# Scan phase: gate loads, SiLU and gate products rescheduled over the scalar and pool engines, with fewer pool pairs in three trips

A Trainium2 kernel in raw Bass, reviewed for correctness before it was run.

## The reference

~~~python
import numpy as np
import jax
import jax.numpy as jnp
def _softmax(x, axis=-1):
    return jax.nn.softmax(x, axis=axis)
def _gelu(x):
    return jax.nn.gelu(x, approximate=True)
def _silu(x):
    return jax.nn.silu(x)
def _sigmoid(x):
    return jax.nn.sigmoid(x)
def _layernorm(x, axis=-1, eps=1e-05):
    m = jnp.mean(x, axis=axis, keepdims=True)
    v = jnp.var(x, axis=axis, keepdims=True)
    return (x - m) / jnp.sqrt(v + eps)
def _scatter_add(tgt, idx, src, axis=0):
    return tgt.at[idx].add(src)
def _segment_sum(src, seg, n):
    return jax.ops.segment_sum(src, seg, n)
kernel_name = 'mk_decoder_postln_d1_seqx_r4_838ca9'
def setup_inputs(seed: int=0):
    np.random.seed(seed)
    _w = jnp.asarray
    def _rec_inputs():
        import jax
        import jax.numpy as jnp
        _rk = jax.random.key(seed)
        x = -0.0005207 + 1.001 * jax.random.normal(jax.random.fold_in(_rk, 1), (2, 512, 1024), jnp.float32)
        _lenS = 512 - jax.random.randint(jax.random.fold_in(_rk, 7), (2,), 0, max(1, 512 // 4) + 1, jnp.int32)
        _lenS2 = 1024 - jax.random.randint(jax.random.fold_in(_rk, 8), (2,), 0, max(1, 1024 // 4) + 1, jnp.int32)
        _ctx_4096P = jax.random.normal(jax.random.fold_in(_rk, 11), (2, 16, 1024), jnp.float32)
        _ctx_4096c = jax.random.dirichlet(jax.random.fold_in(_rk, 511), 0.3 * jnp.ones((16,), jnp.float32), (2, 1024))
        _ctx_4096t = jnp.einsum('bsk,bkd->bsd', _ctx_4096c, _ctx_4096P)
        _ctx_4096t = _ctx_4096t * jax.lax.rsqrt(jnp.mean(jnp.square(_ctx_4096t)) + 1e-12) * 0.953939
        ctx_4096 = -0.00010331 + 0.999899 * (_ctx_4096t + 0.3 * jax.random.normal(jax.random.fold_in(_rk, 611), (2, 1024, 1024), jnp.float32))
        return (x, ctx_4096)
    x, ctx_4096 = _rec_inputs()
    def _L0_attn_setup():
        import jax, jax.numpy as jnp
        import numpy as np
        from jax import lax
        H = 1024
        DIN = 2048
        N = 16
        K = 4
        R = 64
        B_SZ = 2
        L = 512
        EPS = 1e-06
        def rmsnorm(x, w):
            return x * lax.rsqrt(jnp.mean(x * x, axis=-1, keepdims=True) + EPS) * w
        def _selective_scan(x, dt, A, Bm, Cm):
            xT = jnp.transpose(x, (2, 0, 1))
            dtT = jnp.transpose(dt, (2, 0, 1))
            BT = jnp.transpose(Bm, (2, 0, 1))
            CT = jnp.transpose(Cm, (2, 0, 1))
            def step(h, inp):
                x_t, dt_t, B_t, C_t = inp
                dA = jnp.exp(dt_t[..., None] * A)
                dBx = dt_t[..., None] * B_t[:, None, :] * x_t[..., None]
                h = dA * h + dBx
                y = jnp.einsum('bdn,bn->bd', h, C_t)
                return (h, y)
            h0 = jnp.zeros((x.shape[0], x.shape[1], A.shape[1]), dtype=x.dtype)
            _, ys = lax.scan(step, h0, (xT, dtT, BT, CT))
            return jnp.transpose(ys, (1, 2, 0))
        key = jax.random.key(seed)
        ks = jax.random.split(key, 8)
        hidden_states = jax.random.normal(ks[0], (B_SZ, L, H), dtype=jnp.float32)
        s = 0.02
        in_proj_w = jax.random.normal(ks[1], (H, 2 * DIN), dtype=jnp.float32) * s
        conv_w = jax.random.normal(ks[2], (DIN, K), dtype=jnp.float32) * 0.2
        conv_b = jax.random.normal(ks[3], (DIN,), dtype=jnp.float32) * 0.02
        x_proj_w = jax.random.normal(ks[4], (R + 2 * N, DIN), dtype=jnp.float32) * s
        dt_proj_w = jax.random.normal(ks[5], (DIN, R), dtype=jnp.float32) * s
        dt_bias = jax.random.normal(ks[6], (DIN,), dtype=jnp.float32) * 0.5 - 4.0
        A_log = jnp.log(jnp.broadcast_to(jnp.arange(1, N + 1, dtype=jnp.float32)[None, :], (DIN, N)))
        D_param = jnp.ones((DIN,), dtype=jnp.float32)
        out_proj_w = jax.random.normal(ks[7], (H, DIN), dtype=jnp.float32) * s
        dt_ln_w = jnp.ones((R,), dtype=jnp.float32)
        B_ln_w = jnp.ones((N,), dtype=jnp.float32)
        C_ln_w = jnp.ones((N,), dtype=jnp.float32)
        return dict(hidden_states=hidden_states, in_proj_w=in_proj_w, conv_w=conv_w, conv_b=conv_b, x_proj_w=x_proj_w, dt_proj_w=dt_proj_w, dt_bias=dt_bias, A_log=A_log, D_param=D_param, out_proj_w=out_proj_w, dt_ln_w=dt_ln_w, B_ln_w=B_ln_w, C_ln_w=C_ln_w)
    _L0_attn_all = _L0_attn_setup()
    _L0_attn_in = {k: v for k, v in _L0_attn_all.items() if k in ('in_proj_w', 'conv_w', 'conv_b', 'x_proj_w', 'dt_proj_w', 'dt_bias', 'A_log', 'D_param', 'out_proj_w', 'dt_ln_w', 'B_ln_w', 'C_ln_w')}
    del _L0_attn_all
    def _L0_xattn_setup():
        import jax, jax.numpy as jnp
        import numpy as np
        B, Q, D = (8, 64, 1024)
        CTX = 1024
        H, KV, HD = (16, 4, 96)
        G = H // KV
        key = jax.random.key(seed)
        ks = jax.random.split(key, 6)
        s = 0.02
        return {'latents': jax.random.normal(ks[0], (B, Q, D), jnp.float32), 'context': jax.random.normal(ks[1], (B, CTX, D), jnp.float32), 'Wq': jax.random.normal(ks[2], (H * HD, D), jnp.float32) * s, 'Wk': jax.random.normal(ks[3], (KV * HD, D), jnp.float32) * s, 'Wv': jax.random.normal(ks[4], (KV * HD, D), jnp.float32) * s, 'Wo': jax.random.normal(ks[5], (D, H * HD), jnp.float32) * s}
    _L0_xattn_all = _L0_xattn_setup()
    _L0_xattn_in = {k: v for k, v in _L0_xattn_all.items() if k in ('Wq', 'Wk', 'Wv', 'Wo')}
    del _L0_xattn_all
    def _L0_ffn_setup():
        import jax, jax.numpy as jnp
        import numpy as np
        BS = 128
        FP8_MAX = 448.0
        def act_quant(x):
            T, K = x.shape
            xb = x.reshape(T, K // BS, BS)
            amax = jnp.max(jnp.abs(xb), axis=-1)
            scale = amax / FP8_MAX + 1e-12
            xq = (xb / scale[:, :, None]).reshape(T, K)
            return (xq, scale)
        def linear_dsv3(x, wq, w_scale):
            T, K = x.shape
            N = wq.shape[0]
            xq, xs = act_quant(x)
            xdq = (xq.reshape(T, K // BS, BS) * xs[:, :, None]).reshape(T, K)
            wdq = (wq.reshape(N // BS, BS, K // BS, BS) * w_scale[:, None, :, None]).reshape(N, K)
            return xdq @ wdq.T
        key = jax.random.key(seed)
        ks = jax.random.split(key, 4)
        DIM, INTER = (1024, 3584)
        def make_qweight(k, n, m):
            w = jax.random.normal(k, (n, m), dtype=jnp.float32) * 0.02
            wb = w.reshape(n // BS, BS, m // BS, BS)
            amax = jnp.max(jnp.abs(wb), axis=(1, 3))
            scale = amax / FP8_MAX + 1e-12
            wq = (wb / scale[:, None, :, None]).reshape(n, m)
            return (wq, scale)
        x = jax.random.normal(ks[0], (2, 256, DIM), dtype=jnp.float32)
        w1, w1_scale = make_qweight(ks[1], INTER, DIM)
        w3, w3_scale = make_qweight(ks[2], INTER, DIM)
        w2, w2_scale = make_qweight(ks[3], DIM, INTER)
        return {'x': x, 'w1': w1, 'w1_scale': w1_scale, 'w3': w3, 'w3_scale': w3_scale, 'w2': w2, 'w2_scale': w2_scale}
    _L0_ffn_all = _L0_ffn_setup()
    _L0_ffn_in = {k: v for k, v in _L0_ffn_all.items() if k in ('w1', 'w1_scale', 'w3', 'w3_scale', 'w2', 'w2_scale')}
    del _L0_ffn_all
    return {'x': x, 'ctx_4096': ctx_4096, 'L0_attn_in_proj_w': _L0_attn_in['in_proj_w'], 'L0_attn_conv_w': _L0_attn_in['conv_w'], 'L0_attn_conv_b': _L0_attn_in['conv_b'], 'L0_attn_x_proj_w': _L0_attn_in['x_proj_w'], 'L0_attn_dt_proj_w': _L0_attn_in['dt_proj_w'], 'L0_attn_dt_bias': _L0_attn_in['dt_bias'], 'L0_attn_A_log': _L0_attn_in['A_log'], 'L0_attn_D_param': _L0_attn_in['D_param'], 'L0_attn_out_proj_w': _L0_attn_in['out_proj_w'], 'L0_attn_dt_ln_w': _L0_attn_in['dt_ln_w'], 'L0_attn_B_ln_w': _L0_attn_in['B_ln_w'], 'L0_attn_C_ln_w': _L0_attn_in['C_ln_w'], 'L0_xattn_Wq': _L0_xattn_in['Wq'], 'L0_xattn_Wk': _L0_xattn_in['Wk'], 'L0_xattn_Wv': _L0_xattn_in['Wv'], 'L0_xattn_Wo': _L0_xattn_in['Wo'], 'L0_ffn_w1': _L0_ffn_in['w1'], 'L0_ffn_w1_scale': _L0_ffn_in['w1_scale'], 'L0_ffn_w3': _L0_ffn_in['w3'], 'L0_ffn_w3_scale': _L0_ffn_in['w3_scale'], 'L0_ffn_w2': _L0_ffn_in['w2'], 'L0_ffn_w2_scale': _L0_ffn_in['w2_scale']}
def reference(x, ctx_4096, L0_attn_in_proj_w, L0_attn_conv_w, L0_attn_conv_b, L0_attn_x_proj_w, L0_attn_dt_proj_w, L0_attn_dt_bias, L0_attn_A_log, L0_attn_D_param, L0_attn_out_proj_w, L0_attn_dt_ln_w, L0_attn_B_ln_w, L0_attn_C_ln_w, L0_xattn_Wq, L0_xattn_Wk, L0_xattn_Wv, L0_xattn_Wo, L0_ffn_w1, L0_ffn_w1_scale, L0_ffn_w3, L0_ffn_w3_scale, L0_ffn_w2, L0_ffn_w2_scale):
    import jax
    import jax.numpy as jnp
    def _L0_attn_ref(hidden_states, in_proj_w, conv_w, conv_b, x_proj_w, dt_proj_w, dt_bias, A_log, D_param, out_proj_w, dt_ln_w, B_ln_w, C_ln_w):
        import jax, jax.numpy as jnp
        import numpy as np
        from jax import lax
        H = 1024
        DIN = 2048
        N = 16
        K = 4
        R = 64
        B_SZ = 2
        L = 512
        EPS = 1e-06
        def rmsnorm(x, w):
            return x * lax.rsqrt(jnp.mean(x * x, axis=-1, keepdims=True) + EPS) * w
        def _selective_scan(x, dt, A, Bm, Cm):
            xT = jnp.transpose(x, (2, 0, 1))
            dtT = jnp.transpose(dt, (2, 0, 1))
            BT = jnp.transpose(Bm, (2, 0, 1))
            CT = jnp.transpose(Cm, (2, 0, 1))
            def step(h, inp):
                x_t, dt_t, B_t, C_t = inp
                dA = jnp.exp(dt_t[..., None] * A)
                dBx = dt_t[..., None] * B_t[:, None, :] * x_t[..., None]
                h = dA * h + dBx
                y = jnp.einsum('bdn,bn->bd', h, C_t)
                return (h, y)
            h0 = jnp.zeros((x.shape[0], x.shape[1], A.shape[1]), dtype=x.dtype)
            _, ys = lax.scan(step, h0, (xT, dtT, BT, CT))
            return jnp.transpose(ys, (1, 2, 0))
        proj = hidden_states @ in_proj_w
        x, z = jnp.split(proj, 2, axis=-1)
        x = jnp.transpose(x, (0, 2, 1))
        z = jnp.transpose(z, (0, 2, 1))
        Lq = x.shape[-1]
        xp = jnp.pad(x, ((0, 0), (0, 0), (K - 1, 0)))
        xc = conv_b[None, :, None]
        for k in range(K):
            xc = xc + conv_w[None, :, k:k + 1] * xp[:, :, k:k + Lq]
        xc = jax.nn.silu(xc)
        ssm_p = jnp.einsum('bdl,ed->ble', xc, x_proj_w)
        dt_r = rmsnorm(ssm_p[..., :R], dt_ln_w)
        Bm = rmsnorm(ssm_p[..., R:R + N], B_ln_w)
        Cm = rmsnorm(ssm_p[..., R + N:], C_ln_w)
        dt = jnp.einsum('blr,dr->bdl', dt_r, dt_proj_w)
        dt = jax.nn.softplus(dt + dt_bias[None, :, None])
        A = -jnp.exp(A_log)
        Bm = jnp.transpose(Bm, (0, 2, 1))
        Cm = jnp.transpose(Cm, (0, 2, 1))
        ys = _selective_scan(xc, dt, A, Bm, Cm)
        y = (ys + D_param[None, :, None] * xc) * jax.nn.silu(z)
        return jnp.einsum('bdl,hd->blh', y, out_proj_w)
    def _L0_xattn_ref(latents, context, Wq, Wk, Wv, Wo):
        import jax, jax.numpy as jnp
        import numpy as np
        B, Q, D = (8, 64, 1024)
        CTX = 1024
        H, KV, HD = (16, 4, 96)
        G = H // KV
        b, q_len, _ = latents.shape
        hidden = jnp.concatenate([context, latents], axis=1)
        s_len = hidden.shape[1]
        q = (latents @ Wq.T).reshape(b, q_len, H, HD)
        k = (hidden @ Wk.T).reshape(b, s_len, KV, HD)
        v = (hidden @ Wv.T).reshape(b, s_len, KV, HD)
        q = q.transpose(0, 2, 1, 3).reshape(b, KV, G, q_len, HD)
        k = k.transpose(0, 2, 1, 3)
        v = v.transpose(0, 2, 1, 3)
        scale = 1.0 / jnp.sqrt(jnp.asarray(HD, q.dtype))
        scores = jnp.einsum('bkgqd,bksd->bkgqs', q, k) * scale
        attn = jax.nn.softmax(scores.astype(jnp.float32), axis=-1).astype(q.dtype)
        out = jnp.einsum('bkgqs,bksd->bkgqd', attn, v)
        out = out.reshape(b, H, q_len, HD).transpose(0, 2, 1, 3).reshape(b, q_len, H * HD)
        return out @ Wo.T
    def _L0_ffn_ref(x, w1, w1_scale, w3, w3_scale, w2, w2_scale):
        import jax, jax.numpy as jnp
        import numpy as np
        BS = 128
        FP8_MAX = 448.0
        def act_quant(x):
            T, K = x.shape
            xb = x.reshape(T, K // BS, BS)
            amax = jnp.max(jnp.abs(xb), axis=-1)
            scale = amax / FP8_MAX + 1e-12
            xq = (xb / scale[:, :, None]).reshape(T, K)
            return (xq, scale)
        def linear_dsv3(x, wq, w_scale):
            T, K = x.shape
            N = wq.shape[0]
            xq, xs = act_quant(x)
            xdq = (xq.reshape(T, K // BS, BS) * xs[:, :, None]).reshape(T, K)
            wdq = (wq.reshape(N // BS, BS, K // BS, BS) * w_scale[:, None, :, None]).reshape(N, K)
            return xdq @ wdq.T
        B, S, D = x.shape
        xf = x.reshape(-1, D)
        g = linear_dsv3(xf, w1, w1_scale)
        u = linear_dsv3(xf, w3, w3_scale)
        h = jax.nn.silu(g) * u
        y = linear_dsv3(h, w2, w2_scale)
        return y.reshape(B, S, D)
    x = _layernorm(x + _L0_attn_ref(x, L0_attn_in_proj_w, L0_attn_conv_w, L0_attn_conv_b, L0_attn_x_proj_w, L0_attn_dt_proj_w, L0_attn_dt_bias, L0_attn_A_log, L0_attn_D_param, L0_attn_out_proj_w, L0_attn_dt_ln_w, L0_attn_B_ln_w, L0_attn_C_ln_w), axis=-1)
    x = _layernorm(x + _L0_xattn_ref(x, ctx_4096, L0_xattn_Wq, L0_xattn_Wk, L0_xattn_Wv, L0_xattn_Wo), axis=-1)
    x = _layernorm(x + _L0_ffn_ref(x, L0_ffn_w1, L0_ffn_w1_scale, L0_ffn_w3, L0_ffn_w3_scale, L0_ffn_w2, L0_ffn_w2_scale), axis=-1)
    return x
_drawn_inputs = setup_inputs
def setup_inputs(seed=0):
    import zlib
    import numpy as np
    out = dict(_drawn_inputs(seed))
    spreads = {'L0_attn_D_param': (1.0, 0.6),
     'L0_attn_dt_ln_w': (1.0, 0.6),
     'L0_attn_B_ln_w': (1.0, 0.6),
     'L0_attn_C_ln_w': (1.0, 0.6)}
    factors = {'L0_attn_conv_b': 8.0,
     'L0_attn_x_proj_w': 4.076,
     'L0_attn_dt_proj_w': 8.0,
     'L0_attn_dt_bias': 8.0,
     'L0_attn_A_log': 7.41,
     'L0_ffn_w1_scale': 2.839}
    for name, (base, spread) in spreads.items():
        noise = np.random.default_rng([zlib.crc32(name.encode()), seed]).standard_normal(out[name].shape)
        drawn = base * np.exp(spread * noise) if base else spread * noise
        out[name] = jnp.asarray(drawn.astype(out[name].dtype))
    for name, factor in factors.items():
        out[name] = (out[name] * factor).astype(out[name].dtype)
    return out
~~~

## The kernel before

This version passed the check below.

Parts that the change does not touch are left out, as marked.

~~~python
from collections import namedtuple
from collections import namedtuple
from contextlib import ExitStack
import numpy as np
import concourse.bass as bass
from concourse import mybir
F32 = mybir.dt.float32
F32R = mybir.dt.float32r
ALU = mybir.AluOpType
ACT = mybir.ActivationFunctionType
AX_X = mybir.AxisListType.X
P = 128
B, L, H = 2, 512, 1024
TOK = B * L
HT = H // P
DIN, NS, R, KC = 2048, 16, 64, 4
IT = DIN // P
E = R + 2 * NS
ZN = IT - 2
CTX = 1024
NH, KV, HD = 16, 4, 96
G = NH // KV
S = CTX + L
ST = S // P
QT = L // P
FF = 3584
FT = FF // P
RMS_EPS, LN_EPS = 1e-6, 1e-5
BASE = 16640
TOP = 229344
class Phase:
    def __init__(self, nc):
        self.nc, self.banks, self.sems = nc, ExitStack(), []
    def bank(self, name, shape):
        return self.banks.enter_context(self.nc.psum_tensor(name, shape, F32))
    def sem(self, name):
        self.sems.append(self.nc.alloc_semaphore(name))
        return self.sems[-1]
    def release(self):
# ... lines 40 to 46 left out
        for s in self.sems:
            self.nc.release_semaphore(s)
# ... lines 49 to 69 left out
def mamba_in(nc, res, d, ps_all, scan):
# ... lines 71 to 73 left out
    NT = 2 * IT - ZN
    ND = 4
# ... lines 76 to 108 left out
    w_ld = [sem(f"w_ld{s}") for s in range(2)]
    z_st = [sem(f"z_st{s}") for s in range(2)]
    xc_st = sem("xc_st")
    par_ld, bc_st = sem("par_ld"), sem("bc_st")
# ... lines 113 to 127 left out
    XP_LAST = IT + 1
    xc4 = xc[:].rearrange("p (b i) l -> p b i l", b=B)
    z, dt, u, xc_out = (d[n].rearrange("(b i) p l -> i p b l", b=B) for n in ("z", "dt", "u", "xc"))
    def sync(sp):
# ... lines 132 to 134 left out
        def store_gate(m, s):
            sp.wait_ge(left, m + 2)
            sp.dma_start(z[m - IT], xz[s][:, :, KC - 1:]).then_inc(z_st[s], 16)
        def store_conv(m):
            sp.wait_ge(xc_done, m + 1)
# ... lines 140 to 179 left out
    def scalar(act):
# ... lines 181 to 183 left out
        def next_w(m, s):
            act.wait_ge(main_done, m)
            split_w(1 - s, 16 * (m // 2 + 1 + s))
        def gate(m, s):
            act.wait_ge(main_done, m + 1)
            nc.scalar.activation(xz[s][:, :, KC - 1:], ps[s], ACT.Copy).then_inc(left, 1)
# ... lines 190 to 211 left out
        nc.scalar.activation(sq, ps_xp, ACT.Square).then_inc(sq_done, 1)
        gate(IT, 0)
        act.wait_ge(ms_done, 1)
        nc.scalar.activation(rms, ps_ms, ACT.Sqrt, bias=eps[:, 0:1]).then_inc(rms_done, 1)
        gate(IT + 1, 1)
        def exponentials(i):
            act.wait_ge(dt_mm, i + 1)
# ... lines 219 to 223 left out
        def logarithm(i):
# ... lines 225 to 227 left out
            nc.scalar.activation(ll[i % ND][:], ee[i % ND][:], ACT.Ln, bias=1.0).then_inc(l_done, 1)
        for group in ([0], *([i, i + 1] for i in range(1, IT - 1, 2)), [IT - 1]):
            for i in group:
                exponentials(i)
            for i in group:
                logarithm(i)
            for it in range(2):
                if group[0] == 4 * it + 5:
                    act.wait_ge(dt_st[it], 16)
                    scan.load_dt(act, it)
                if group[0] == 4 * it + 7:
                    for s in range(2):
                        act.wait_ge(z_st[s], 16 * (NT - IT) // 2)
                    act.wait_ge(u_st[it], 16)
                    scan.load_u(act, it)
    def vector(dve):
# ... lines 244 to 259 left out
        with dve.Fori(0, IT // 2) as j:
            for s in range(2):
# ... lines 262 to 271 left out
                for t in range(1, KC):
                    a, o = (acc, pre) if t % 2 else (pre, acc)
                    dve.wait_ge(conv_step, 4 * m + t)
                    nc.vector.scalar_tensor_tensor(o[s][:], xz[s][:, :, t:t + L], cw[:, m, t:t + 1], a[s][:],
# ... lines 276 to 321 left out
    def tensor(pe):
        def main(m, s, between=None, at=0):
            pe.wait_ge(w_lo_done, m + 1)
            pe.wait_ge(left, m)
            for k in range(HT):
                pe.wait_ge(x_lo_done, k + 1)
                if between is not None and k == at:
                    between()
                for b in range(B):
# ... lines 331 to 370 left out
def mamba_scan(nc, res, d, ps_all):
    def sem(n):
        return res.sem("scan_" + n)
    NIT = B * IT
    CG = 4
    CW = P // CG
    NB = NS // CG
    NK = NS // 2
    NP = NK * NIT
    SL, SG, SA = 4, 4, 3
    NSUM = NP // 2
    KW = KV * HD
    KF = KW // P
    TOKS = 256
    NCH = B * CTX // TOKS
    CV = TOKS // P
    NZ = B * ZN
    PLAN = [[("k", 0, 8), ("v", 0, 8), ("k", 1, 8), ("v", 1, 8), ("k", 2, 8)]]
    for c in range(1, NCH):
        PLAN.append([("k", KF * c, 8), ("v", CV * c, 8), ("k", KF * c + 1, 8), ("z", 2 * c - 2, 4),
                     ("v", CV * c + 1, 8), ("k", KF * c + 2, 8), ("z", 2 * c - 1, 4)])
    PLAN.append([("z", q, 4) for q in range(ZN, NZ)])
    PLAN.append([("o", m, 4 if m < 4 else 6) for m in range(HT)])
    UNITS, ENDS, slot = {}, {}, 2
    for kind, q, step in (unit for group in PLAN for unit in group):
        steps = IT if kind == "o" else HT
        for k in range(0, steps, step):
            UNITS[slot] = (kind, q, range(k, min(k + step, steps)))
            ENDS[kind, q] = slot
            slot += 1
    assert slot <= NSUM
    KV_END = max(ENDS["k", KF * NCH - 1], ENDS["v", CV * NCH - 1])
    GI = KV_END // NB + 1
    GN = 4
    ZC = 2
    def at(k):
        return Arena(nc, "scan", BASE + 1024 * k)
    late = TOP - 4 * B * IT * L
    wk, wv = at(0)("wk", [P, HT, KW]), at(12)("wv", [P, HT, KW])
    cx = [at(24)("cx0", [P, HT, TOKS]), Arena(nc, "scan", at(112).at + 64)("cx1", [P, HT, TOKS])]
    ya = at(0)("ya", [P, IT, L])
    zs = Arena(nc, "scan", at(112).at + 64)("zs", [P, GN, L])
    wc = [at(121 + 8 * i)(f"wc{i}", [P, IT, P]) for i in range(2)]
    b_bc, c_bc = ([at(k + 8 * row)(f"{n}{b}", [P, NB, L]) for b, k in enumerate((121, 32))] for row, n in enumerate(("b_bc", "c_bc")))
    wz = [at(48 + 4 * s)(f"wz{s}", [P, HT, P]) for s in range(ZC)]
    dt = [at((72, 56)[s])(f"dt{s}", [P, CG, L]) for s in range(2)]
    u = [at((80, 88)[s])(f"u{s}", [P, CG, L]) for s in range(2)]
    small = at(64)
    kb = [small(f"kb{s}", [P, TOKS]) for s in range(2)]
    vb = [small(f"vb{s}", [P, KW]) for s in range(2)]
    dbx_at = Arena(nc, "scan", at(96).at + 64)
    dbx = [dbx_at(f"dbx{s}", [P, 2 * L]) for s in range(SL)]
    par = Arena(nc, "scan", late - 6 * 1024)
    a_neg, a_exp = par("a_neg", [P, IT, NS]), par("a_exp", [P, IT, NS])
    d_p, ident, sel = par("d_p", [P, IT]), par("ident", [P, P]), par("sel", [P, CW])
    d_diag = [par(f"d_diag{s}", [P, P]) for s in range(2)]
# ... lines 427 to 437 left out
    c_ld = [sem(f"c_ld{b}") for b in range(B)]
    dt_ld = [sem(f"dt_ld{s}") for s in range(2)]
    u_ld = [sem(f"u_ld{s}") for s in range(2)]
    y_st = [sem(f"y_st{s}") for s in range(2)]
    a_exp_done, a_done, diag_done = sem("a_exp_done"), sem("a_done"), sem("diag_done")
    a_ready, dbx_ready, epi_done = sem("a_ready"), sem("dbx_ready"), sem("epi_done")
    scanned = sem("scanned")
    g_ready, g_pool = sem("g_ready"), sem("g_pool")
    summed = sem("summed")
    wk_ld, k_mm, kb_done = sem("wk_ld"), sem("k_mm"), sem("kb_done")
    cx_ld = [sem(f"cx_ld{i}") for i in range(2)]
    ya_ld, zs_ld, zs_done, ya_done = sem("ya_ld"), sem("zs_ld"), sem("zs_done"), sem("ya_done")
    wc_ld, o_mm = [sem(f"wc_ld{i}") for i in range(2)], sem("o_mm")
    k_st = [sem(f"k_st{s}") for s in range(2)]
    wv_ld, v_mm, vb_done = sem("wv_ld"), sem("v_mm"), sem("vb_done")
    v_st = [sem(f"v_st{s}") for s in range(2)]
    x_ld, z_mm, zb_done, xs_done = sem("x_ld"), sem("z_mm"), sem("zb_done"), sem("xs_done")
    xs_ld = [sem(f"xs_ld{s}") for s in range(2)]
    wz_ld = [sem(f"wz_ld{s}") for s in range(ZC)]
    z_st = [sem(f"z_st{s}") for s in range(2)]
    BY_POOL = (0, NK // 2)
    BEHIND = SL - 1
    EARLY = 3
    def by_pool(n):
        return n % NK in BY_POOL
    def dve_pairs(n):
        return sum(not by_pool(i) for i in range(n))
    def pool_pairs(n):
        return sum(by_pool(i) for i in range(n))
    def drains(n):
        return [unit for unit, end in ENDS.items() if 2 * end + (7 if unit[0] == "v" else 6) == n]
    def load_spread(sp, tile, src, done):
        for a in range(CG):
            sp.dma_start(tile[a * CW:(a + 1) * CW], src.rearrange("(c d) l -> d c l", c=CG)).then_inc(done, 16)
    def load_rows(sp, b):
        for tile, row, done in ((b_bc[b], 0, b_ld[b]), (c_bc[b], NS, c_ld[b])):
            for a in range(CG):
                r = row + NB * a
                sp.dma_start(tile[a * CW:(a + 1) * CW], d["bc"][b, r:r + NB].partition_broadcast(CW)).then_inc(done, 16)
    def load_parameters(sp):
        sp.dma_start(a_exp[:], d["a_log"]).then_inc(par_ld, 16)
        sp.dma_start(d_p[:], d["d_param"]).then_inc(par_ld, 16)
        sp.dma_start(ident[:], d["ident"]).then_inc(par_ld, 16)
        sp.dma_start(sel[:], d["sel"]).then_inc(par_ld, 16)
    def load_dt(sp, it):
        load_spread(sp, dt[it % 2], d["dt"][it], dt_ld[it % 2])
# ... lines 484 to 489 left out
    def load_wz(eng, q):
        eng.dma_start(wz[q % ZC][:], d["w_in"][2 * IT - ZN + q % ZN]).then_inc(wz_ld[q % ZC], 16)
    def load_wc(eng, m):
        eng.dma_start(wc[m % 2][:], d["w_out_t"][m]).then_inc(wc_ld[m % 2], 16)
    def product(pool, n):
        it, k = divmod(n, NK)
        b = it // IT
        if k == 0:
            pool.wait_ge(u_ld[it % 2], 16 * CG * (it // 2 + 1))
            pool.wait_ge(b_ld[b], 16 * CG)
        if n >= SL:
            pool.wait_ge(scanned, n - SL + 1)
        c = 2 * (k % 2)
        nc.gpsimd.tensor_tensor(dbx[n % SL][:].rearrange("p (h l) -> p h l", h=2), u[it % 2][:, c:c + 2],
                                b_bc[b][:, k // 2].unsqueeze(1).to_broadcast([P, 2, L]),
                                ALU.mult).then_inc(dbx_ready, 1)
    def sync(sp, before, free_early):
        def store(it):
            sp.wait_ge(epi_done, it + 1)
            sp.dma_start(d["y"][it], yb[it % 2][:]).then_inc(y_st[it % 2], 16)
        def load_gated(g):
            if g:
                sp.wait_ge(ya_done, GN * g)
            c = slice(GN * g, GN * (g + 1))
            sp.dma_start(ya[:, c], d["y"][c].rearrange("i p l -> p i l")).then_inc(ya_ld, 16)
            sp.dma_start(zs[:], d["z"][c].rearrange("i p l -> p i l")).then_inc(zs_ld, 16)
        sp.wait_ge(before.dt_done, IT)
        load_xs(sp, 1)
        sp.dma_start(wk[:], d["w_k"]).then_inc(wk_ld, 16)
        load_chunk(sp, 0)
        sp.dma_start(wv[:], d["w_v"]).then_inc(wv_ld, 16)
        load_chunk(sp, 1)
        for it in range(NIT):
            if it:
                store(it - 1)
            if it == 1:
                for k in range(HT):
                    sp.dma_start(x[:, k], d["x_t"][k]).then_inc(x_ld, 16)
                for q in range(ZC):
                    load_wz(sp, q)
            if it == 4:
                free_early()
                load_rows(sp, 1)
            if it + 2 < NIT:
                sp.wait_ge(a_ready, 3 * NK * (it + 1))
                load_dt(sp, it + 2)
                sp.wait_ge(dbx_ready, NK * (it + 1))
                load_u(sp, it + 2)
                sp.wait_ge(xs_done, it + 1)
                load_xs(sp, it + 2)
            if it == GI:
                for i in range(2):
                    sp.wait_ge(y_st[i], 16 * IT // 2)
                    sp.wait_ge(z_st[i], 16 * ZN // 2)
                sp.wait_ge(k_mm, KF * NCH)
                sp.wait_ge(v_mm, CV * NCH)
            if GI <= it < GI + IT // GN:
                load_gated(it - GI)
            if it == GI + 1:
                sp.wait_ge(dbx_ready, NP // B)
                sp.wait_ge(g_ready, dve_pairs(NP // B))
                sp.wait_ge(g_pool, pool_pairs(NP // B))
                for m in range(2):
                    load_wc(sp, m)
        store(NIT - 1)
        for s in range(2):
            sp.wait_ge(y_st[s], 16 * NIT // 2)
            sp.wait_ge(k_st[s], 16 * KF * NCH // 2)
            sp.wait_ge(v_st[s], 16 * CV * NCH // 2)
            sp.wait_ge(z_st[s], 16 * (NZ + HT) // 2)
    def scalar(act, before):
        def diagonal(it):
            nc.scalar.activation(d_diag[it % 2][:], ident[:], ACT.Copy, scale=d_p[:, it % IT:it % IT + 1]).then_inc(diag_done, 1)
        def store_keys(q):
            c, i = divmod(q, KF)
            b, at = divmod(c * TOKS, CTX)
            act.wait_ge(k_mm, q + 1)
            act.wait_ge(k_st[q % 2], 16 * (q // 2))
# ... lines 568 to 570 left out
        def store_values(q):
            b, at = divmod(q, CTX // P)
            act.wait_ge(v_mm, q + 1)
            act.wait_ge(v_st[q % 2], 16 * (q // 2))
            nc.scalar.activation(vb[q % 2][:], ps_x[:, 0:KW], ACT.Copy).then_inc(vb_done, 1)
            act.wait_ge(vb_done, q + 1)
            act.dma_start(d["v"][b, :, :, at].rearrange("g p d -> p g d"),
                          vb[q % 2][:].rearrange("p (g d) -> p g d", g=KV)).then_inc(v_st[q % 2], 16)
        def store_z(i, of):
            act.wait_ge(z_st[i % 2], 16 * (i // 2))
            nc.scalar.activation(zb[i % 2][:], ps_x, ACT.Copy).then_inc(zb_done, 1)
            act.wait_ge(zb_done, i + 1)
            act.dma_start(of, zb[i % 2][:]).then_inc(z_st[i % 2], 16)
        def copy_gate(q):
            b, m = divmod(q, ZN)
            act.wait_ge(z_mm, q + 1)
            store_z(q, d["z"][b * IT + IT - ZN + m])
            if q + ZC < NZ:
                load_wz(act, q + ZC)
        def copy_out_product(m):
            act.wait_ge(o_mm, m + 1)
            store_z(NZ + m, d["o"][m])
            if m + 2 < HT:
                load_wc(act, m + 2)
        def silu(g):
            act.wait_ge(zs_ld, 16 * (g + 1))
            nc.scalar.activation(zs[:], zs[:], ACT.Silu).then_inc(zs_done, 1)
        def after(it):
            act.wait_ge(summed, CG * NB * (it + 1))
            act.wait_ge(y_st[it % 2], 16 * (it // 2))
            nc.scalar.activation(yb[it % 2][:], ps_y, ACT.Copy).then_inc(epi_done, 1)
        copy_out = {"z": copy_gate, "k": store_keys, "v": store_values, "o": copy_out_product}
        def free_a(n):
            if by_pool(n):
                act.wait_ge(scanned, n + 1)
            else:
                act.wait_ge(g_ready, dve_pairs(n) + 1)
        act.wait_ge(par_ld, 16 * 4)
        nc.scalar.activation(a_exp[:], a_exp[:], ACT.Exp).then_inc(a_exp_done, 1)
        act.wait_ge(a_exp_done, 1)
        nc.scalar.activation(a_neg[:], a_exp[:], ACT.Copy, scale=-1.0).then_inc(a_done, 1)
        act.wait_ge(a_done, 1)
        diagonal(0)
        for n in range(NP):
            it, k = divmod(n, NK)
            if k == 0:
                act.wait_ge(dt_ld[it % 2], 16 * CG * (it // 2 + 1))
            if k == 3 and it:
                after(it - 1)
            for kind, q in drains(n):
                copy_out[kind](q)
                if kind == "k" and q % KF == KF - 1 and q // KF + 2 < NCH:
                    load_chunk(act, q // KF + 2)
            if k == 5 and GI < it <= GI + IT // GN:
                silu(it - GI - 1)
            if k == 6 and it + 1 < NIT:
                act.wait_ge(summed, CG * NB * it + CG)
                diagonal(it + 1)
            if n >= SA:
                free_a(n - SA)
            else:
                act.wait_ge(before.r_done, IT - 2 + n)
            at = ps_a[n % SA]
            for h in range(2):
                c = 2 * (k % 2) + h
                e = 2 * k + h
                nc.scalar.activation(at[:, h * L + h:(h + 1) * L], dt[it % 2][:, c, h:L], ACT.Exp,
                                     scale=a_neg[:, it % IT, e:e + 1]).then_inc(a_ready, 1)
            nc.scalar.activation(at[:, L:L + 1], ident[:, 0:1], ACT.Copy, scale=0.0).then_inc(a_ready, 1)
        for n in range(NP, NP + 8):
            for kind, q in drains(n):
                copy_out[kind](q)
        after(NIT - 1)
    def vector(dve):
        def times_c(n):
            dve.wait_ge(scanned, n + 1)
            if n >= SG:
                dve.wait_ge(summed, CG * ((n - SG) // 2 + 1))
            nc.vector.tensor_tensor(g[n % SG][:].rearrange("p (h l) -> p h l", h=2),
                                    ps_a[n % SA].rearrange("p (h l) -> p h l", h=2),
                                    c_bc[n // (NP // B)][:, n % NK // 2].unsqueeze(1).to_broadcast([P, 2, L]),
                                    ALU.mult).then_inc(g_ready, 1)
        for n in range(NP):
            dve.wait_ge(dbx_ready, n + 1)
            dve.wait_ge(a_ready, 3 * n + 3)
            if by_pool(n) and n >= SG:
                dve.wait_ge(summed, CG * ((n - SG) // 2 + 1))
            out = g[n % SG] if by_pool(n) else ps_a[n % SA]
            nc.vector.tensor_tensor_scan(out[:], ps_a[n % SA], dbx[n % SL][:], 0.0, ALU.mult, ALU.add).then_inc(scanned, 1)
            if n and not by_pool(n - 1):
                if n % (NP // B) == 2:
                    dve.wait_ge(c_ld[n // (NP // B)], 16 * CG)
                times_c(n - 1)
        times_c(NP - 1)
    def gpsimd(pool):
        def times_c(n):
            v = g[n % SG][:].rearrange("p (h l) -> p h l", h=2)
            b = n // (NP // B)
            pool.wait_ge(c_ld[b], 16 * CG)
            pool.wait_ge(scanned, n + 1)
            nc.gpsimd.tensor_tensor(v, v, c_bc[b][:, n % NK // 2].unsqueeze(1).to_broadcast([P, 2, L]),
                                    ALU.mult).then_inc(g_pool, 1)
        def gate(i):
            pool.wait_ge(ya_ld, 16 * (i // GN + 1))
            pool.wait_ge(zs_done, i // GN + 1)
            nc.gpsimd.tensor_tensor(ya[:, i], ya[:, i], zs[:, i % GN], ALU.mult).then_inc(ya_done, 1)
        for n in range(NP):
            if n >= EARLY:
                product(pool, n)
            if n >= BEHIND and by_pool(n - BEHIND):
                times_c(n - BEHIND)
            group, k = divmod(n - NK * (GI + 2), NK)
            if 0 <= group < IT // GN and k % 2:
                gate(GN * group + k // 2)
    def tensor(pe, before):
        def wait_product(n):
            if by_pool(n):
                pe.wait_ge(g_pool, pool_pairs(n) + 1)
            else:
                pe.wait_ge(g_ready, dve_pairs(n) + 1)
        def free_x(kind, q):
            done = {o: sum(unit[0] == o and end < ENDS[kind, q] for unit, end in ENDS.items()) for o in "kvzo"}
            if done["z"] + done["o"]:
                pe.wait_ge(zb_done, done["z"] + done["o"])
            if done["k"]:
                pe.wait_ge(kb_done, done["k"])
            if done["v"]:
                pe.wait_ge(vb_done, done["v"])
        def key_unit(q, ks):
            c, i = divmod(q, KF)
            if i == 0:
                pe.wait_ge(wk_ld, 16)
                pe.wait_ge(cx_ld[c % 2], 16 * (c // 2 + 1))
            for k in ks:
                last = nc.tensor.matmul(ps_x[:, 0:TOKS], wk[:, k, i * P:(i + 1) * P], cx[c % 2][:, k], start=k == 0, stop=k == HT - 1)
            return last, k_mm
        def value_unit(q, ks):
            c, i = divmod(q, CV)
            pe.wait_ge(wv_ld, 16)
            for k in ks:
                last = nc.tensor.matmul(ps_x[:, 0:KW], cx[c % 2][:, k, i * P:(i + 1) * P], wv[:, k], start=k == 0, stop=k == HT - 1)
            return last, v_mm
        def gate_unit(q, ks):
            b = q // ZN
            pe.wait_ge(x_ld, 16 * HT)
            pe.wait_ge(wz_ld[q % ZC], 16 * (q // ZC + 1))
# ... lines 717 to 719 left out
        def out_unit(m, ks):
            pe.wait_ge(wc_ld[m % 2], 16 * (m // 2 + 1))
            pe.wait_ge(ya_done, IT)
            for k in ks:
                last = nc.tensor.matmul(ps_x, wc[m % 2][:, k], ya[:, k], start=k == 0, stop=k == IT - 1)
# ... lines 725 to 728 left out
        for t in range(NSUM):
            it, m = divmod(t, NB)
            if m == 0:
                if it:
# ... lines 733 to 745 left out
            if t in UNITS:
# ... lines 747 to 749 left out
                last, done = units[kind](q, ks)
                if t == ENDS[kind, q]:
                    last.then_inc(done, 1)
    return Scan(sync, scalar, vector, gpsimd, tensor, load_parameters, load_rows, load_dt, load_u, load_xs, product, EARLY)
# ... lines 754 to 779 left out
class Norm:
    def __init__(self, nc, res, phase, v, mean_w, eps, sq, std, rstd, ps_mean, ps_var, summed=False, shared=0, like=None):
# ... lines 782 to 790 left out
        self.parts = v.shape[2] // L
        self.const_set = like.const_set if like else sem("const_set")
        self.set, self.total_done, self.mean_done = sem("set"), sem("total_done"), sem("mean_done")
        self.c_done, self.sq_done = sem("c_done"), sem("sq_done")
# ... lines 795 to 805 left out
    def add(self, dve, m):
        dve.wait_ge(self.set, 2)
        dve.wait_ge(self.total_done, m)
        self.nc.vector.tensor_tensor(self.total[:], self.total[:], self.tile(m), ALU.add).then_inc(self.total_done, 1)
# ... lines 810 to 822 left out
    def center_tile(self, dve, m):
        dve.wait_ge(self.mean_done, 1)
        self.nc.vector.tensor_tensor(self.tile(m), self.tile(m), self.ps_mean, ALU.subtract).then_inc(self.c_done, 1)
# ... lines 826 to 830 left out
    def variance(self, pe):
        if self.summed:
            pe.wait_ge(self.sq_used, HT)
            for b in range(self.parts):
                last = self.nc.tensor.matmul(self.ps_var[:, b], self.mean_w[:], self.sq_total[:, b], start=True, stop=True)
        else:
            for m in range(HT):
                pe.wait_ge(self.sq_done, m + 1)
# ... lines 839 to 847 left out
    def squares(self, act, tiles):
        for m in tiles:
# ... lines 850 to 852 left out
            self.nc.scalar.activation(self.sq[m % 2][:], self.tile(m), ACT.Square).then_inc(self.sq_done, 1)
# ... lines 854 to 862 left out
    def scale_tile(self, dve, m):
        self.nc.vector.tensor_tensor(self.tile(m), self.tile(m), self.rstd[:], ALU.mult).then_inc(self.out_done, 1)
# ... lines 865 to 868 left out
    def pool(self, pool):
        pool.wait_ge(self.rstd_done, 1)
        pool.wait_ge(self.c_done, HT)
        for m in range(self.by_vector, HT):
            self.nc.gpsimd.tensor_tensor(self.tile(m), self.tile(m), self.rstd[:], ALU.mult).then_inc(self.out_pool, 1)
    def wait_tile(self, eng, m):
        if m < self.by_vector:
            eng.wait_ge(self.out_done, m + 1)
        else:
            eng.wait_ge(self.out_pool, m - self.by_vector + 1)
    def sync(self, sp, out):
# ... lines 880 to 887 left out
def project_norm_qkv(nc, res, d, ps, heads):
# ... lines 889 to 891 left out
    KT = IT
    NSTEP = KT
    KW = KV * HD
    KF = KW // P
    QF = NH * HD // P
    VT = L // P
# ... lines 898 to 915 left out
    a = [first(f"a{s}", [P, L]) for s in range(2)]
    gate = [first(f"gate{s}", [P, L]) for s in range(2)]
    a_hi = [first(f"a_hi{s}", [P, L], F32R) for s in range(2)]
    a_lo = [first(f"a_lo{s}", [P, L], F32R) for s in range(2)]
# ... lines 920 to 956 left out
    def sync(sp):
        def load(n):
# ... lines 959 to 961 left out
            sp.dma_start(a[s][:], d["y"][IT + n]).then_inc(a_ld[s], 16)
            sp.dma_start(gate[s][:], d["z"][IT + n]).then_inc(a_ld[s], 16)
            sp.dma_start(w[s][:], d["w_out"][n]).then_inc(w_ld[s], 16)
        def store_keys(b):
# ... lines 966 to 1004 left out
    def scalar(act):
        def step(n):
            s = n % 2
            act.wait_ge(a_ld[s], 32 * (n // 2 + 1))
            nc.scalar.activation(gate[s][:], gate[s][:], ACT.Silu).then_inc(silu_done, 1)
            if n >= 2:
                act.wait_ge(used, n - 1)
# ... lines 1012 to 1018 left out
        def split_and_square(b, m):
            act.wait_ge(c_done[b], m + 1)
            nc.scalar.activation(h_hi[b][:, m], one(b, m), ACT.Copy).then_inc(h_hi_done[b], 1)
            if m > 2 or (b and m):
                act.wait_ge(sq_used[b if m > 2 else 0], m - 2 if m > 2 else HT - 1)
            nc.scalar.activation(sq[m % 2][:] if m else sq_total[b][:], one(b, m), ACT.Square).then_inc(sq_done[b], 1)
        def roots(b):
            act.wait_ge(var_col_done, b + 1)
# ... lines 1027 to 1045 left out
        for n in range(NSTEP):
            step(n)
            if n in (6, 10):
                split_w(n // 4 - 1)
# ... lines 1050 to 1069 left out
    def vector(dve):
        def step(n):
            s = n % 2
            dve.wait_ge(hi_done, 2 * n + 1)
# ... lines 1074 to 1088 left out
        def sum_tile(b, m):
            dve.wait_ge(v_done, HT * b + m + 1)
            if m > 1:
                dve.wait_ge(total_done[b], m - 1)
            nc.vector.tensor_tensor(total[b][:], total[b][:] if m > 1 else one(b, 0), one(b, m), ALU.add).then_inc(total_done[b], 1)
        def center(b):
            dve.wait_ge(mean_done[b], 1)
# ... lines 1096 to 1125 left out
        for n in range(NSTEP):
            step(n)
            if n in (6, 10):
                split_w(n // 4 - 1)
# ... lines 1130 to 1158 left out
    def gpsimd(pool):
# ... lines 1160 to 1171 left out
        for n in range(NSTEP):
            s = n % 2
            pool.wait_ge(silu_done, n + 1)
            nc.gpsimd.tensor_tensor(a[s][:], a[s][:], gate[s][:], ALU.mult).then_inc(gated, 1)
        for b in range(B):
            add_squares(b)
# ... lines 1178 to 1180 left out
    def tensor(pe):
        def step(n):
            s, k = n % 2, n
            pe.wait_ge(lo_done, 2 * n + 2)
# ... lines 1185 to 1237 left out
        for n in range(NSTEP):
            step(n)
        pe.wait_ge(const_set, 2)
        pe.wait_ge(v_done, HT + 2)
# ... lines 1242 to 1266 left out
def attention(nc, res, d, ps):
    def sem(n):
        return res.sem("at_" + n)
    NHD = B * NH
    NW = B * KV
    SCALE = 1.0 / float(HD) ** 0.5
    NSL = 6
    NQ = 4
    LAG = 4
# ... lines 1276 to 1296 left out
    NB = S // L
# ... lines 1298 to 1310 left out
    SET, POOL_SET = 4, 3
    SPLIT_AT = ((1, 4), (1, 7), (1, 10), (2, 1), (2, 4), (2, 9))
    MAX_AT = (0, 2, 5, 7)
# ... lines 1314 to 1323 left out
    def sync(sp, free_early):
# ... lines 1325 to 1328 left out
        for hd in range(NHD):
            w, g = divmod(hd, G)
            if g == 0 and w + 1 < NW:
                sp.wait_ge(v_lo_done, w + 1)
# ... lines 1333 to 1343 left out
    def split_kv(act, w, part):
        s = w % 2
        if part < 3:
            c = slice(part * L, (part + 1) * L)
            act.wait_ge(k_ld, 16 * (w + 1))
            nc.scalar.activation(k_hi[s][0:HD, c], k[:, c], ACT.Copy).then_inc(k_hi_done, 1)
        else:
            c = slice((part - 3) * ST // 3, (part - 2) * ST // 3)
            act.wait_ge(v_ld, 16 * (w + 1))
# ... lines 1353 to 1369 left out
    def scalar(act):
        for hd in range(NHD):
            w, g = divmod(hd, G)
            for t in range(ST):
                n = ST * hd + t
# ... lines 1375 to 1416 left out
    def vector(dve):
# ... lines 1418 to 1427 left out
        for hd in range(NHD):
            w, g = divmod(hd, G)
            more = hd + 1 < NHD
            if more:
# ... lines 1432 to 1470 left out
    def transposes(pe, hd):
        pe.wait_ge(max_done, QT * hd + QT)
        if hd:
            pe.wait_ge(row_done, hd)
        else:
            pe.wait_ge(id_done, 1)
        for i in range(QT):
            last = nc.tensor.matmul(ps_t[:, i * P:(i + 1) * P], neg_max[:, i], ident_r[:], start=True, stop=True)
        last.then_inc(t_mm, 1)
    def tensor(pe, banks_free):
# ... lines 1481 to 1489 left out
        def values(n):
            hd, t = divmod(n, ST)
            pe.wait_ge(p_lo_done, n + 1)
            if t == 0:
# ... lines 1494 to 1499 left out
        for hd in range(NHD):
            w, g = divmod(hd, G)
            pe.wait_ge(row_done, hd + 1)
            pe.wait_ge(q_lo_done, hd + 1)
# ... lines 1504 to 1545 left out
def attention_out_feed_forward(nc, res, d, attn, out):
    KT = NH * HD // P
    KH = KT // 2
    NLB = 2 * HT
    HK = HT // 2
    NJ = FT // 2
    NM = 7
    NW, NX = 8, 4
# ... lines 1554 to 1615 left out
    NP = len(order)
# ... lines 1617 to 1619 left out
    ND = NM * NJ
# ... lines 1621 to 1628 left out
    def kept_p0(h):
        return u3 if h == 1 else p0
    def left(h, q):
        e, c = {0: (0, 0), 5: (0, 1), 6: (1, 1)}.get(q, (None, None))
        return bank_s(h) if e is None else raw[h % 2][:, e, HK * c:HK * (c + 1)]
    a_ld = [[sem(f"a_ld{b}_{i}") for i in range(KT // 2)] for b in range(B)]
    wo_ld = [sem(f"wo_ld{s}") for s in range(2)]
# ... lines 1636 to 1661 left out
    with nc.Block() as block:
        @block.sync
        def _(sp):
# ... lines 1665 to 1682 left out
            def load_w2(j):
                if j:
                    sp.wait_ge(ac_st, 16 * NM * j)
                else:
                    sp.wait_ge(x_lo_done, len(pieces))
                    for i in range(3):
# ... lines 1689 to 1783 left out
        def _(act):
# ... lines 1785 to 1802 left out
            def round_w(n):
# ... lines 1804 to 1806 left out
                elif n == NW - 1:
                    act.wait_ge(wo_used, B * NLB)
                else:
                    act.wait_ge(a_lo_done, KT)
                if q in (1, 2, 3, 4):
                    act.wait_ge(s_done, sums[n])
                else:
                    act.wait_ge(ws_done, h + 1)
                nc.scalar.activation(w_hi[n % NW][:], left(h, q), ACT.Copy).then_inc(w_hi_done, 1)
            def keep_p0(h):
# ... lines 1817 to 1820 left out
                nc.scalar.activation(kept_p0(h)[:], bank(h, 0), ACT.Copy).then_inc(p0_done, 1)
            def silu(h, q, i, ready, done):
                j = h // 2
                act.wait_ge(ready, h + 1)
                if j:
                    act.wait_ge(h_st, 48 * j)
                    act.wait_ge(t_done, 4 * j)
                else:
                    act.wait_ge(x_lo_done, len(pieces))
                    for s in x_st:
                        act.wait_ge(s, 16)
                nc.scalar.activation(hb[i][:], bank(h, q), ACT.Silu).then_inc(done, 1)
            def round_down(n):
# ... lines 1834 to 1837 left out
                act.wait_ge(hr_ld[n % NX], 16 * (n // NX + 1))
                act.wait_ge(mm, NP + n - NX + 1 if n >= NX else at[2 * NJ - 1, 0] + 1)
                nc.scalar.activation(hs_hi[n % NX][:], hr[n % NX][:], ACT.Copy).then_inc(hs_hi_done, 1)
            def square(b, m):
# ... lines 1842 to 1889 left out
            for n, (h, q) in enumerate(order):
# ... lines 1891 to 1896 left out
                if h % 2 == 0:
                    if q == 3:
                        silu(h, 3, 1, c12_done, sg12_done)
                    elif q == 4:
                        silu(h, 1, 3, c22_done, sg22_done)
                    elif q == 5:
                        silu(h, 5, 0, c11_done, sg11_done)
                    elif q == 6:
                        silu(h, 6, 2, c21_done, sg21_done)
            act.wait_ge(const2, 2)
            nc.scalar.activation(eps2[:, 1:2], eps2[:, 0:1], ACT.Sqrt).then_inc(const2, 1)
# ... lines 1908 to 1924 left out
        def _(dve):
# ... lines 1926 to 1928 left out
            def add_o(b, m):
                dve.wait_ge(wo_used, NLB * b + 2 * m + 2)
                c = ln_x[b].tile(m)
# ... lines 1932 to 1947 left out
            def sum_w(n):
                if n >= NP or order[n][1] not in (1, 2, 3, 4):
                    return
                h, q = order[n]
# ... lines 1952 to 1994 left out
            def sum_h(j, i, of, than):
                if j:
                    dve.wait_ge(t_st, 64 * j)
                else:
                    for s in x_st:
                        dve.wait_ge(s, 16)
# ... lines 2001 to 2009 left out
            def take(r):
                dve.wait_ge(mm, NP + NJ * (r + 1))
                for i in range(HK):
# ... lines 2013 to 2019 left out
                    elif r in (2, 4):
                        dve.wait_ge(du_done, HK * (r // 2 - 1) + i + 1)
                        if r == 2:
                            dve.wait_ge(y11_done, i + 1)
                        else:
                            dve.wait_ge(y12_done, 2 * HK)
                        nc.vector.tensor_tensor(v[i][:], v[i][:], p, ALU.add).then_inc(du_done, 1)
# ... lines 2027 to 2142 left out
            for n in range(ND):
                r, k = divmod(n, NJ)
                if k == NJ - 1 and 0 < r < NM - 1:
                    take(r)
# ... lines 2147 to 2169 left out
        def _(pool):
# ... lines 2171 to 2194 left out
            def add_total(b, m):
                if m > 1:
                    pool.wait_ge(tot_done[b], m - 1)
                of = y_tile(0, b) if m == 1 else total[b][:]
                nc.gpsimd.tensor_tensor(total[b][:], of, y_tile(m, b), ALU.add).then_inc(tot_done[b], 1)
            pool.wait_ge(sc_ld, 48)
# ... lines 2201 to 2225 left out
            for m in range(1, HT):
                if m < HK:
                    pool.wait_ge(y12_done, 2 * HK + m + 1)
                else:
                    pool.wait_ge(y22_done, m + 1)
                add_total(1, m)
# ... lines 2232 to 2236 left out
            for m in range(1, HT):
                pool.wait_ge(sq_done[1], m + 1)
                if m > 1:
                    pool.wait_ge(sq_used[1], m - 1)
                of = sq2[0] if m == 1 else total_sq[1]
                nc.gpsimd.tensor_tensor(total_sq[1][:], of[:], sq2[m % 2][:], ALU.add).then_inc(sq_used[1], 1)
            pool.wait_ge(rstd_done[1], 1)
# ... lines 2244 to 2337 left out
def decoder_layer(nc, d):
    for name, shape in (("bc", [B, 2 * NS, L]), ("o", [HT, P, L]), ("z", [B * IT, P, L]), ("xc", [B * IT, P, L]), ("dt", [B * IT, P, L]), ("u", [B * IT, P, L]),
                        ("y", [B * IT, P, L]), ("x1", [HT, P, TOK]),
                        ("q", [B, NH * HD, L]), ("k", [B, KV * HD, S]), ("v", [B, KV, P, ST, HD]), ("attn", [B * NH, HD, L]), ("x2", [HT, P, TOK]), ("ac", [7, FT // 2, P, L]), ("hc", [7, FT // 2, P, L])):
        d[name] = nc.dram_tensor(name, shape, F32, kind="Internal").ap()
# ... lines 2343 to 2350 left out
def kernel(**inputs):
# ... lines 2352 to 2362 left out
    arrays = {
# ... lines 2364 to 2388 left out
        "sel": np.tile(np.eye(P // 4, dtype=np.float32), (4, 1)),
# ... lines 2390 to 2393 left out
    d = {n[3:]: nc.dram_tensor(n, v.shape, F32, kind="ExternalInput").ap() for n, v in arrays.items()}
    d["out"] = nc.dram_tensor("out", (HT, P, TOK), F32, kind="ExternalOutput").ap()
# ... lines 2396 to 2399 left out
~~~

## The change

The gating of batch 0 inside the scan phase is spread out. The sync queue loads the `ya` groups without waiting for earlier gating, while the scalar engine loads each `zs` group itself and applies SiLU to it. The new `GATE_FIRST` and `GATE_EVERY` give every group a window of twelve pairs, and the pool engine multiplies four tiles in each window. During three trips (`FEWER`) the pool hands its second pair to the vector engine.

~~~diff
--- before.py
+++ after.py
@@ -401,8 +401,9 @@
     assert slot <= NSUM
     KV_END = max(ENDS["k", KF * NCH - 1], ENDS["v", CV * NCH - 1])
     GI = KV_END // NB + 1
     GN = 4
+    GATE_FIRST, GATE_EVERY = 2 * ENDS["z", ZN - 1] + 8, 12
     ZC = 2
     def at(k):
         return Arena(nc, "scan", BASE + 1024 * k)
     late = TOP - 4 * B * IT * L
@@ -455,12 +456,13 @@
     xs_ld = [sem(f"xs_ld{s}") for s in range(2)]
     wz_ld = [sem(f"wz_ld{s}") for s in range(ZC)]
     z_st = [sem(f"z_st{s}") for s in range(2)]
     BY_POOL = (0, NK // 2)
+    FEWER = range(GI + 2, GI + 5)
     BEHIND = SL - 1
     EARLY = 3
     def by_pool(n):
-        return n % NK in BY_POOL
+        return n % NK in BY_POOL and not (n % NK and n // NK in FEWER)
     def dve_pairs(n):
         return sum(not by_pool(i) for i in range(n))
     def pool_pairs(n):
         return sum(by_pool(i) for i in range(n))
@@ -507,13 +509,10 @@
         def store(it):
             sp.wait_ge(epi_done, it + 1)
             sp.dma_start(d["y"][it], yb[it % 2][:]).then_inc(y_st[it % 2], 16)
         def load_gated(g):
-            if g:
-                sp.wait_ge(ya_done, GN * g)
             c = slice(GN * g, GN * (g + 1))
             sp.dma_start(ya[:, c], d["y"][c].rearrange("i p l -> p i l")).then_inc(ya_ld, 16)
-            sp.dma_start(zs[:], d["z"][c].rearrange("i p l -> p i l")).then_inc(zs_ld, 16)
         sp.wait_ge(before.dt_done, IT)
         load_xs(sp, 1)
         sp.dma_start(wk[:], d["w_k"]).then_inc(wk_ld, 16)
         load_chunk(sp, 0)
@@ -539,9 +538,8 @@
                 load_xs(sp, it + 2)
             if it == GI:
                 for i in range(2):
                     sp.wait_ge(y_st[i], 16 * IT // 2)
-                    sp.wait_ge(z_st[i], 16 * ZN // 2)
                 sp.wait_ge(k_mm, KF * NCH)
                 sp.wait_ge(v_mm, CV * NCH)
             if GI <= it < GI + IT // GN:
                 load_gated(it - GI)
@@ -591,8 +589,15 @@
             act.wait_ge(o_mm, m + 1)
             store_z(NZ + m, d["o"][m])
             if m + 2 < HT:
                 load_wc(act, m + 2)
+        def load_gates(g):
+            if g:
+                act.wait_ge(ya_done, GN * g)
+            else:
+                for i in range(2):
+                    act.wait_ge(z_st[i], 16 * ZN // 2)
+            act.dma_start(zs[:], d["z"][GN * g:GN * (g + 1)].rearrange("i p l -> p i l")).then_inc(zs_ld, 16)
         def silu(g):
             act.wait_ge(zs_ld, 16 * (g + 1))
             nc.scalar.activation(zs[:], zs[:], ACT.Silu).then_inc(zs_done, 1)
         def after(it):
@@ -620,10 +625,13 @@
             for kind, q in drains(n):
                 copy_out[kind](q)
                 if kind == "k" and q % KF == KF - 1 and q // KF + 2 < NCH:
                     load_chunk(act, q // KF + 2)
-            if k == 5 and GI < it <= GI + IT // GN:
-                silu(it - GI - 1)
+            group, step = divmod(n - GATE_FIRST, GATE_EVERY)
+            if 0 <= group < IT // GN and step == 0:
+                load_gates(group)
+            if 0 <= group < IT // GN and step == GATE_EVERY // 2:
+                silu(group)
             if k == 6 and it + 1 < NIT:
                 act.wait_ge(summed, CG * NB * it + CG)
                 diagonal(it + 1)
             if n >= SA:
@@ -678,11 +686,11 @@
             if n >= EARLY:
                 product(pool, n)
             if n >= BEHIND and by_pool(n - BEHIND):
                 times_c(n - BEHIND)
-            group, k = divmod(n - NK * (GI + 2), NK)
-            if 0 <= group < IT // GN and k % 2:
-                gate(GN * group + k // 2)
+            group, step = divmod(n - GATE_FIRST, GATE_EVERY)
+            if 0 <= group < IT // GN and 0 < step - GATE_EVERY // 2 <= GN:
+                gate(GN * group + step - GATE_EVERY // 2 - 1)
     def tensor(pe, before):
         def wait_product(n):
             if by_pool(n):
                 pe.wait_ge(g_pool, pool_pairs(n) + 1)
~~~

## The check

The check is the build for the chip, then a run in the instruction-level simulator with its race detector on. The run must end, and the outputs must be finite and agree with the reference within bounds. The ways it can end:

A. it passes
B. a data race: two accesses to the same memory (SBUF, PSUM or DRAM) that nothing orders, a PSUM bank conflict among them
C. a semaphore race: a wait that different increments can meet, or an increment or clear that is not ordered with a wait and can change what the wait sees
D. deadlock or hang: instructions wait on each other for ever, whether the build finds the cycle, the simulator stops, or the run times out
E. NaN or inf turns up in an output or on the way
F. wrong values: finite, but they differ from the reference by more than the check allows
G. a read of memory that was never written or still holds another tile's data, or an access out of bounds
H. the build refuses the kernel: no space, an operand or instruction that the hardware rules do not allow, or a check of the builder such as low-precision accumulation
I. the chip stops the program with an error

## The review, before the run

**Constants.** NP = 256, NSUM = 128, GI = 17. `ENDS["z", 13]` is 69, so GATE_FIRST = 146.
- Gate loads come at n = 146, 158, 170 and 182.
- SiLU comes at 152, 164, 176 and 188.
- Gates come at 153–156, 165–168, 177–180 and 189–192.
- FEWER is trips 19–21. All 16 gates are issued, each once.

**`ya_ld`: the place that deserves the least trust.** Four sync DMAs increment this one semaphore. The pool waits on partial counts: `pool.wait_ge(ya_ld, 16 * (i // GN + 1))`, so 16, 32, 48 and 64. The old `load_gated` began with `sp.wait_ge(ya_done, GN * g)`. That kept load g behind the gates of group g-1, which had themselves waited for load g-1, so only one increment could be in flight. The wait is gone.

What still stands between load 0 (sync trip 17) and load 1 (sync trip 18):
- `epi_done` >= 18, from `after(17)` at scalar n = 147.
- `a_ready` >= 456, reached by scalar n = 151.
- `dbx_ready` >= 152, reached by `product(151)`.
- `xs_done` >= 19.

None of these depends on load 0 having landed. The first instruction that waits on `ya_ld` is `gate(0)`, at pool n = 153, after `product(151)`. So loads 0 and 1 may both be in flight, and the wait for 16 can be met by load 1 or by a mixture of engine completions from both. The Trainium skill's DMA page says that completion is not FIFO per issuing engine, and that two DMAs in flight sharing a semaphore make such a wait unsound.

Load 2 has the same fault. Trip 19 needs `dbx_ready` >= 160, which follows gates 0–3, and those waited for 16 only, so load 2 is not ordered after load 1.

By time, load 0 has roughly eight pairs to land, so the simulated values would probably be right. The order is still not expressed. The rest of the code gives each load in flight its own semaphore (`cx_ld`, `wc_ld`, `a_ld{b}_{i}`) or waits for the full total (`x_ld`, `par_ld`).

**`ya` bytes.** The four slices are disjoint. They overlap `wk`, `wv` and `cx[0]`, and sync still waits for `k_mm` 24 and `v_mm` 16. The `y_st` waits remain. Safe.

**`zs`.** It shares space with `cx[1]`. The scalar engine waited for `v_mm` 16 at n = 139 and `k_mm` 24 at n = 140, before n = 146. Later loads wait for `ya_done` 4g, which implies the earlier SiLU and its reads. `zs_ld` therefore has one load in flight. Safe.

**DRAM `z`.** Rows 2–15 are covered by `z_st` >= 112 on both slots. `store_z(13)` is at n = 144 and `store_z(14)` at n = 148, so nothing else can supply that count. Rows 0 and 1 were awaited by the scalar engine in `mamba_in`. Safe.

**Deadlock.**
- The scalar engine at n = 158 needs `gate(3)` at pool n = 156. That needs `scanned` 153, and the scalar engine has already fed it.
- n = 170 needs `gate(7)` at pool 168, with `scanned` 165.
- n = 182 needs `gate(11)` at pool 180, with `scanned` 177.
- `load_u(21)` is issued in sync trip 19, which depends on nothing later than about n = 159.
- The output units begin at slot 98 (pairs 196 and 197), after `gate(15)` at pool 192. No cycle.

**FEWER.** `by_pool` feeds `dve_pairs`, `pool_pairs`, `free_a`, `wait_product` and both `times_c` routines, so pairs 156, 164 and 172 move consistently. The totals at 128 do not change. `times_c(156)` waits for `summed` 308, which needs pool `times_c(152)` at n = 155. That is reachable.

**PSUM, shapes and numerics.** The in-place scan, bank use and operand shapes are those of ordinary vector pairs. The arithmetic is unchanged.

A 13%, B 5%, C 77%, D 2%, E 0.5%, F 1%, G 0.5%, H 0.5%, I 0.5%

Forecast: C

## The result

The version failed with a semaphore race.

~~~text
SemaphoreRace: SP (I-609) increments semaphore 126:scan_ya_ld from 16 to 32 and is not ordered after Pool (I-4985)'s wait for it >= 16, which can be met by SP (I-594) (incremented it to 16) and also by this update: on hardware the wait may pass after either.
~~~

## The repair

A later version passed the same check. Against the failing version:

~~~diff
--- before.py
+++ after.py
@@ -441,19 +441,20 @@
     u_ld = [sem(f"u_ld{s}") for s in range(2)]
     y_st = [sem(f"y_st{s}") for s in range(2)]
     a_exp_done, a_done, diag_done = sem("a_exp_done"), sem("a_done"), sem("diag_done")
     a_ready, dbx_ready, epi_done = sem("a_ready"), sem("dbx_ready"), sem("epi_done")
     scanned = sem("scanned")
     g_ready, g_pool = sem("g_ready"), sem("g_pool")
     summed = sem("summed")
     wk_ld, k_mm, kb_done = sem("wk_ld"), sem("k_mm"), sem("kb_done")
     cx_ld = [sem(f"cx_ld{i}") for i in range(2)]
-    ya_ld, zs_ld, zs_done, ya_done = sem("ya_ld"), sem("zs_ld"), sem("zs_done"), sem("ya_done")
+    ya_ld = [sem(f"ya_ld{g}") for g in range(IT // GN)]
+    zs_ld, zs_done, ya_done = sem("zs_ld"), sem("zs_done"), sem("ya_done")
     wc_ld, o_mm = [sem(f"wc_ld{i}") for i in range(2)], sem("o_mm")
     k_st = [sem(f"k_st{s}") for s in range(2)]
     wv_ld, v_mm, vb_done = sem("wv_ld"), sem("v_mm"), sem("vb_done")
     v_st = [sem(f"v_st{s}") for s in range(2)]
     x_ld, z_mm, zb_done, xs_done = sem("x_ld"), sem("z_mm"), sem("zb_done"), sem("xs_done")
     xs_ld = [sem(f"xs_ld{s}") for s in range(2)]
     wz_ld = [sem(f"wz_ld{s}") for s in range(ZC)]
     z_st = [sem(f"z_st{s}") for s in range(2)]
     BY_POOL = (0, NK // 2)
@@ -505,19 +506,19 @@
         nc.gpsimd.tensor_tensor(dbx[n % SL][:].rearrange("p (h l) -> p h l", h=2), u[it % 2][:, c:c + 2],
                                 b_bc[b][:, k // 2].unsqueeze(1).to_broadcast([P, 2, L]),
                                 ALU.mult).then_inc(dbx_ready, 1)
     def sync(sp, before, free_early):
         def store(it):
             sp.wait_ge(epi_done, it + 1)
             sp.dma_start(d["y"][it], yb[it % 2][:]).then_inc(y_st[it % 2], 16)
         def load_gated(g):
             c = slice(GN * g, GN * (g + 1))
-            sp.dma_start(ya[:, c], d["y"][c].rearrange("i p l -> p i l")).then_inc(ya_ld, 16)
+            sp.dma_start(ya[:, c], d["y"][c].rearrange("i p l -> p i l")).then_inc(ya_ld[g], 16)
         sp.wait_ge(before.dt_done, IT)
         load_xs(sp, 1)
         sp.dma_start(wk[:], d["w_k"]).then_inc(wk_ld, 16)
         load_chunk(sp, 0)
         sp.dma_start(wv[:], d["w_v"]).then_inc(wv_ld, 16)
         load_chunk(sp, 1)
         for it in range(NIT):
             if it:
                 store(it - 1)
@@ -673,19 +674,19 @@
     def gpsimd(pool):
         def times_c(n):
             v = g[n % SG][:].rearrange("p (h l) -> p h l", h=2)
             b = n // (NP // B)
             pool.wait_ge(c_ld[b], 16 * CG)
             pool.wait_ge(scanned, n + 1)
             nc.gpsimd.tensor_tensor(v, v, c_bc[b][:, n % NK // 2].unsqueeze(1).to_broadcast([P, 2, L]),
                                     ALU.mult).then_inc(g_pool, 1)
         def gate(i):
-            pool.wait_ge(ya_ld, 16 * (i // GN + 1))
+            pool.wait_ge(ya_ld[i // GN], 16)
             pool.wait_ge(zs_done, i // GN + 1)
             nc.gpsimd.tensor_tensor(ya[:, i], ya[:, i], zs[:, i % GN], ALU.mult).then_inc(ya_done, 1)
         for n in range(NP):
             if n >= EARLY:
                 product(pool, n)
             if n >= BEHIND and by_pool(n - BEHIND):
                 times_c(n - BEHIND)
             group, step = divmod(n - GATE_FIRST, GATE_EVERY)
             if 0 <= group < IT // GN and 0 < step - GATE_EVERY // 2 <= GN:
~~~

## Why

**The fault.** The four `ya` loads share one semaphore:

`sp.dma_start(ya[:, c], d["y"][c].rearrange("i p l -> p i l")).then_inc(ya_ld, 16)`

The pool waits for a partial count of it: `pool.wait_ge(ya_ld, 16 * (i // GN + 1))`. For tiles 0–3 that is 16, for tiles 4–7 it is 32, and so on. A wait for 16 names load 0 only if load 1 cannot add to the count before load 0 has landed.

In the version before, this held because of two removed lines in `load_gated`, `if g:` and `sp.wait_ge(ya_done, GN * g)`. Load 1 then started only after four gates. Each of them had waited for `ya_ld` first, so one load was in flight at a time. The change deletes the two lines and leaves the shared semaphore and its partial waits as they were.

**The order of events.** NK is 8 and GI is 17, so load 0 is issued in sync trip 17 and load 1 in sync trip 18. Before load 1, the visible waits of trip 18 are:
- `epi_done` >= 18;
- `a_ready` >= 456;
- `dbx_ready` >= 152;
- `xs_done` >= 19.

The pool meets the third with `product` of pair 151. GATE_FIRST is 146, and the first gate of a group comes at step 7, so `gate(0)` is issued at pool n = 153, after that product. Nothing makes load 1 wait for the gate.

The message says this. SP (I-594) takes the semaphore to 16 and SP (I-609) takes it from 16 to 32. The pool's wait for >= 16 may pass after either. Only tiles 0–3 wait for 16, and loads 2 and 3 come after their gates, so the two increments belong to loads 0 and 1.

By the same count the later loads are no better. Load 2 needs `dbx_ready` >= 160, while the first wait for 32, in `gate(4)`, is at pool n = 165. Load 3 needs 168, while the first wait for 48, in `gate(8)`, is at n = 177. The tool reports only the first case.

**The repair.** These lines remove the fault together:
- `ya_ld = [sem(f"ya_ld{g}") for g in range(IT // GN)]` makes four semaphores;
- `.then_inc(ya_ld[g], 16)` gives each of them exactly one load;
- `pool.wait_ge(ya_ld[i // GN], 16)` waits for the full count of the load that fills the tile.

No other instruction adds to a given `ya_ld[g]`, so its 16 can only mean that load g has landed. This is a cure and not a way to quiet the checker, because the gate now waits for the bytes it reads. The loads may still overlap, which is harmless because they write disjoint slices of `ya`. The remaining line of the diff, which declares `zs_ld, zs_done, ya_done`, only moves `ya_ld` out of the old tuple.

The repair leaves `FEWER`, `load_gates`, the SiLU placement and the gate windows alone, and that version passed. They are therefore not the cause. `zs_ld` stays one shared semaphore with partial waits and is accepted: in the scalar engine's own order `silu(g - 1)`, with its wait on `zs_ld`, comes before `load_gates(g)`, which also waits for `ya_done`, so one `zs` load is in flight at a time.

Putting the `ya_done` wait back into `load_gated` should also restore the order, at the price of holding up the sync queue (not run).

**Not settled.** The message does not say which of the four gates holds I-4985. No run shows whether the failing version would have produced wrong numbers.

## On a chip

It can do harm on a chip. The Trainium skill's DMA page ("DMA: Bandwidth & Descriptors") states that when two DMAs in flight share a semaphore, early engine completions of the second can fill the count for the first, and reports stale reads from this on trn2; here a gate could multiply old bytes of `ya`, or a late write could overwrite a gated tile. By pair count load 0 has about a trip's head start, which nothing enforces, so harm would most likely need a slow engine, and no chip run is shown.

## The review in hindsight

The review was right in the letter, the semaphore and the mechanism. The deciding step was to take the deleted `sp.wait_ge(ya_done, GN * g)` and ask what still stood between load 0 and load 1. It listed the waits of sync trip 18, found `dbx_ready` >= 152 to be the pool's contribution, and placed `gate(0)` at pool n = 153, after `product(151)`. That is the pair of increments the tool names.

One step is right but less spelled out than the rest. For load 2 it argues "those waited for 16 only, so load 2 is not ordered after load 1". That is true; the race on that load is against the wait for 32. Placing `gate(4)` at pool n = 165, after `product(159)`, shows it by the same method.

## What to carry to other kernels

When a change removes a wait in front of a DMA, look for every partial-count wait on the semaphore that DMA increments. The removed wait may have been what kept a single load in flight, even if the buffers are disjoint and need no protection. A wait for 16·(g+1) on a shared semaphore is not sound if load g+1 can be in flight before load g has landed; in that case give each load in flight its own semaphore. Check it by numbers: find the latest thing the next load waits for, directly or through other engines, and see whether the consumer's wait comes before or after it in its engine's code order.
